# A change to a kernel

A Trainium2 kernel in raw Bass. Each change is traced through the code before it is run; then its result is given, and at the end why.

## The inputs

The reference program's inputs, by name, type and shape:

~~~text
x: float32 [4, 512, 512]
fside_BxS2xS2_0: float32 [4, 512, 512]
ctx_1024: float32 [4, 512, 256]
L0_attn_Wq: float32 [512, 512]
L0_attn_bq: float32 [512]
L0_attn_Wk: float32 [256, 512]
L0_attn_bk: float32 [256]
L0_attn_Wv: float32 [256, 512]
L0_attn_bv: float32 [256]
L0_attn_Wo: float32 [512, 512]
L0_attn_bo: float32 [512]
L0_attn_rand_matrix: float32 [16, 32]
L0_ffn_lut: float32 [16]
L0_ffn_gate_idx: int32 [1376, 512]
L0_ffn_up_idx: int32 [1376, 512]
L0_ffn_down_idx: int32 [512, 1376]
~~~

## The kernel

This version passes the check below. Parts that the changes do not touch are left out, as marked.

~~~python
from contextlib import ExitStack
import numpy as np
import concourse.bass as bass
from concourse import mybir
F32 = mybir.dt.float32
F16 = mybir.dt.float16
BF16 = mybir.dt.bfloat16
I32 = mybir.dt.int32
U16 = mybir.dt.uint16
ALU = mybir.AluOpType
ACT = mybir.ActivationFunctionType
AX = mybir.AxisListType
P = 128
B, S, D = 4, 512, 512
TILES = S // P
KD = D // P
H, HKV, DH = 16, 8, 32
E = DH // 2
HQK = H + HKV
NQK = HQK * DH
NQKV = NQK + HKV * DH
T8 = P // 16
# ... lines 23 to 26 left out
WIDTH = [min(P, HID - P * o) for o in range(OC)]
LUT = 16
WSCALE = 64.0
MAGIC = 1.5 * 2.0 ** 23
# ... lines 31 to 34 left out
TURN = float(np.float32(2 * np.pi * (1 - 4e-7)))
DEC = HID // 4
# ... lines 37 to 77 stand in the diff
        def pb(name, shape, dt):
            return ctx.enter_context(nc.psum_tensor(name, shape, dt))
        def sem(name):
            return ctx.enter_context(nc.semaphore(name))
        wqkv_h = sb("wqkv_h", [P, KD, NQKV], F16)
# ... lines 83 to 86 left out
        gate_l = sb("gate_l", [P, KD, HID], F16)
        up_h = sb("up_h", [P, KD, HID], F16)
        up_l = sb("up_l", [P, KD, HID], F16)
        down_h = sb("down_h", [P, OC, D], F16)
# ... lines 91 to 103 stand in the diff
        phalf = sb("phalf", [P, KD], F32)
        mhalf = sb("mhalf", [P, HQK], F32)
# ... lines 106 to 136 stand in the diff
        bw = sb("bw", [P, TILES * D], F32)
        mixed = sb("mixed", [P, 2, D], F32)
        wrow = sb("wrow", [P, D], F32)
        small = sb("small", [P, 64], F32)
        peak_x, peak_w = mixed[:, 0, :], mixed[:, 1, :]
# ... lines 142 to 160 left out
        sil = ffn_reg[:, OC * D:OC * D + 2 * S].rearrange("p (b s) -> p b s", b=2)
        dec_t = ffn_reg[:, 0:16 * DEC].rearrange("p (b j n) -> p b j n", b=2, j=8)
        dec_bits = ffn_reg[:, 16 * DEC:19 * DEC].bitcast(U16).rearrange("p (b j n) -> p b j n", b=2, j=3)
        dec_i = xbuf[:, 0:2 * DEC].bitcast(I32).rearrange("p (b n) -> p b n", b=2)
# ... lines 165 to 188 stand in the diff
        w_in, lut_ready = [sem("w_in_0"), sem("w_in_1")], sem("lut_ready")
        setup_p, setup_v, setup_a = sem("setup_p"), sem("setup_v"), sem("setup_a")
        cast_done, low_bit, bits_ready = sem("cast_done"), sem("low_bit"), sem("bits_ready")
        pool_pair = sem("pool_pair")
        idx_in = [sem("idx_in_0"), sem("idx_in_1")]
        pairs_done, picked, dec_hi, dec_lo = sem("pairs_done"), sem("picked"), sem("dec_hi"), sem("dec_lo")
        x_in = [sem(f"x_in_{m}") for m in range(TILES)]
        xnat_in, side_in, ctx_in = sem("xnat_in"), sem("side_in"), sem("ctx_in")
        x1_out, x1_back, x2_out = sem("x1_out"), sem("x1_back"), sem("x2_out")
        xres_in = [sem("xres_in_0"), sem("xres_in_1")]
# ... lines 199 to 214 stand in the diff
            sem("peak_ready"), sem("peakT_ready"), sem("ratio_ready"), sem("root_ready"),
            sem("smooth_ready"), sem("srow_ready"))
        steps_ready, quant_ready = sem("steps_ready"), sem("quant_ready")
        xqT_ready, wqT_ready, xqT_done, wqT_done = (
            sem("xqT_ready"), sem("wqT_ready"), sem("xqT_done"), sem("wqT_done"))
# ... lines 220 to 248 left out
                def slot(name, m=0):
                    beside(r, place(name, m), name)
# ... lines 251 to 262 left out
        def first(i):
            return isinstance(i, int) and i == 0
        def dec_target(k):
# ... lines 266 to 270 left out
            cols = slice(D // 2 * a, D // 2 * a + D // 2)
            return down_h[0:WIDTH[o], o, cols], down_l[0:WIDTH[o], o, cols], WIDTH[o], D // 2
        def ffn_bank(n, wide):
# ... lines 274 to 280 stand in the diff
                sp.dma_start(xa[:, m, :], xperm[0, P * m:P * m + P, :]).then_inc(x_in[m], 16)
            sp.dma_start(lut_sb[:], lut.rearrange("(a n) -> a n", a=1).broadcast_to([P, LUT])).then_inc(lut_in, 16)
# ... lines 283 to 296 left out
            for a in range(2):
                sp.dma_start(stage_w[a].rearrange("p (k n) -> p k n", k=2),
                             wqkv.rearrange("(a k p) n -> a p k n", a=2, p=P)[a]).then_inc(w_in[a], 16)
            sp.dma_start(stage_b[:, 0:NQKV], bqkv.rearrange("(a n) -> a n", a=1).broadcast_to([2, NQKV])).then_inc(const_in, 16)
            sp.dma_start(stage_b[:, NQKV:NQKV + D], bo.rearrange("(a n) -> a n", a=1).broadcast_to([2, D])).then_inc(const_in, 16)
            sp.dma_start(rowsel_sb, rowsel).then_inc(const_in, 16)
# ... lines 303 to 311 stand in the diff
                    load_idx(2)
            def decode(k, part):
                if part == 0:
# ... lines 315 to 326 stand in the diff
                        sp.wait_ge(norm_ready[1], TILES * (2 * i - 2) + m + 1)
                        sp.nop(nofuse=True)
                        sp.dma_start(xa[:, m, :], xperm[i, P * m:P * m + P, :]).then_inc(x_in[m], 16)
                slot("stats")
                sp.wait_ge(xT_ready, KD * (i + 1))
                sp.dma_start(xa[:], xnat[i].rearrange("(t p) d -> p t d", p=P)).then_inc(xnat_in, 16)
                slot("norm")
# ... lines 334 to 349 stand in the diff
                    sp.dma_start(x1_dram[i].rearrange("(t p) d -> t p d", p=P)[m], xa[:, m, :]).then_inc(x1_out, 16)
                slot("out")
# ... lines 352 to 358 stand in the diff
                elif step == "w_T" and r == 0:
                    sp.wait_ge(wqT_ready, 2 * i + 1)
                    sp.dma_start(ctx_sb, ctx_w[i].rearrange("(t p) d -> p t d", p=P)).then_inc(ctx_in, 16)
                elif step == "x_T" and r == 1:
# ... lines 363 to 387 left out
                        load_residual(j, m + 2)
            schedule(setup, attention, quant, decode, unit, sp)
# ... lines 390 to 396 stand in the diff
            pool.wait_ge(setup_p, 4)
            def cast(k):
# ... lines 399 to 405 left out
            def pair(k):
# ... lines 407 to 433 left out
            def attention(i, slot):
                def inverse_norms(m):
                    pool.wait_ge(n2_ready, TILES * i + m + 1)
                    nc.gpsimd.tensor_tensor(rn[:], rn[:], mhalf[:], ALU.pow).then_inc(rn_ready, 1)
                rsqrt_rows(0, i + 1)
                slot("stats")
                slot("norm")
# ... lines 441 to 456 stand in the diff
                if step == "norm2":
                    rsqrt_rows(1, 2 * i + 1)
# ... lines 459 to 471 left out
        def _(act):
            nc.scalar.preload_act_table(ACT.Silu)
            def setup(part):
# ... lines 475 to 478 left out
                elif part == 1:
                    act.wait_ge(setup_v, 1)
                    nc.scalar.activation(bias_h[:], stage_b, ACT.Copy).then_inc(setup_a, 1)
                    for a in range(2):
                        act.wait_ge(w_in[a], 16)
                        nc.scalar.activation(wqkv_h[:, 2 * a:2 * a + 2, :].rearrange("p k n -> p (k n)"), stage_w[a], ACT.Copy,
                                             scale=WSCALE).then_inc(setup_a, 1)
                else:
                    act.wait_ge(wo_in, 16)
                    nc.scalar.activation(wo_h[:].rearrange("p k n -> p (k n)"), stage_o, ACT.Copy,
                                         scale=WSCALE).then_inc(setup_a, 1)
            def pair(k, j):
                if k < CHUNKS:
# ... lines 492 to 497 left out
                    nc.scalar.activation(dec_t[0:rows, k % 2, j, 0:w], dec_low[k % 2][0:rows, 0:w], ACT.Identity,
                                         scale=lut_d[0:rows, j:j + 1],
                                         bias=lut_sb[0:rows, 2 * j:2 * j + 1]).then_inc(pairs_done, 1)
# ... lines 501 to 503 left out
            def normalize(a, n, src, dst):
                act.wait_ge(nmr_ready[a], n)
                for m in range(TILES):
                    nc.scalar.activation(dst[:, m, :], src[:, m, :], ACT.Identity, scale=rstd2[a][:, m:m + 1],
                                         bias=nmr2[a][:, m:m + 1]).then_inc(norm_ready[a], 1)
# ... lines 509 to 518 stand in the diff
                for k in range(KD):
                    act.wait_ge(xT_ready, KD * i + k + 1)
                    nc.scalar.activation(xnT[:, 0, k, :], fb[:, k, :], ACT.Copy).then_inc(xT_hi, 1)
                slot("norm")
                squares(0)
# ... lines 524 to 554 stand in the diff
                kd = (KD, KI)[r]
                if step == "norm2":
                    if not first(i):
# ... lines 558 to 581 left out
            def unit(j, u, wide):
                if u < OC:
# ... lines 584 to 587 left out
                    nc.scalar.activation(sil[0:M, u % 2, :], ffn_bank(2 * u, wide)[0:M], ACT.Silu,
                                         scale=1.0 / WSCALE).then_inc(silu_ready, 1)
# ... lines 590 to 595 left out
        def _(dve):
            V = nc.vector
            a_links, q_links = [0], [0]
            def setup(part):
                if part == 0:
                    dve.wait_ge(lut_in, 16)
                    V.tensor_scalar(lut_sb[:], lut_sb[:], WSCALE, None, ALU.mult).then_inc(lut_ready, 1)
                    dve.wait_ge(lut_ready, 1)
                    pairs = lut_sb[:].rearrange("p (j a) -> p a j", a=2)
                    V.tensor_tensor(lut_d[:], pairs[:, 1], pairs[:, 0], ALU.subtract).then_inc(lut_ready, 1)
                    bits(0)
# ... lines 607 to 623 stand in the diff
                        V.scalar_tensor_tensor(out=wqkv_l[:, half, :].rearrange("p k n -> p (k n)"), in0=stage_w[a], scalar=WSCALE,
                                               in1=wqkv_h[:, half, :].rearrange("p k n -> p (k n)"),
                                               op0=ALU.mult, op1=ALU.subtract).then_inc(setup_v, 1)
# ... lines 627 to 670 left out
            def norm_stats(a, i, n, src, link):
                stats, mv = stats2[a], mv2[a]
                if src is not None:
                    for m in range(TILES):
                        if a == 0:
                            dve.wait_ge(x_in[m], 16 * (i + 1))
                        last = V.bn_stats(stats[:, m, :], src[:, m, :])
                    link(i, last)
                else:
                    stats = x1_stats
                dve.nop(nofuse=True)
                for m in range(TILES):
                    last = V.bn_aggr(mv[:, m, :], stats[:, m, :])
# ... lines 684 to 686 left out
                V.scalar_tensor_tensor(out=nmr2[a][:], in0=mv[:, :, 0], scalar=-1.0, in1=rstd2[a][:],
                                       op0=ALU.mult, op1=ALU.mult).then_inc(nmr_ready[a], 1)
            def attention(i, slot):
# ... lines 690 to 705 stand in the diff
                norm_stats(0, i, i + 1, xa, link_a)
                slot("stats")
                for k in range(KD):
# ... lines 709 to 758 stand in the diff
                    if m < TILES:
                        dve.wait_ge(attn_ready, TILES * i + m + 1)
                        V.scalar_tensor_tensor(out=xa[:, m, :], in0=fb[:, m, :], scalar=1.0 / WSCALE, in1=xa[:, m, :],
                                               op0=ALU.mult, op1=ALU.add).then_inc(x1_ready, 1)
# ... lines 763 to 767 left out
            def quant(i, step, r):
                def link(ins):
                    link_q(i, ins)
# ... lines 771 to 839 left out
            def unit(j, u, wide):
# ... lines 841 to 845 left out
                if u > OC:
# ... lines 847 to 849 left out
                    V.scalar_tensor_tensor(out=xres[:, m % 2, :], in0=ffn_bank(m, wide), scalar=1.0 / WSCALE ** 2, in1=xres[:, m % 2, :],
                                           op0=ALU.mult, op1=ALU.add).then_inc(y_done, 1)
            schedule(setup, attention, quant, decode, unit, dve)
        @block.tensor
        def _(pe):
# ... lines 855 to 865 stand in the diff
                    for a, b in ((lh, rh), (lh, rl), (ll, rh)):
                        n += 1
                        last = T.matmul(dst, a, b, start=start and n == 1, stop=stop and n == total)
                return last
            def spread(dst, cols, blocks):
                for k in range(blocks):
                    last = T.matmul(dst[:, P * k:P * k + P], cols[:, k:k + 1].broadcast_to([P, P]), id32[:],
# ... lines 873 to 877 left out
            def attention(i, slot):
                def qkv(m):
                    n = TILES * i + m + 1
                    if m == 0:
# ... lines 882 to 887 stand in the diff
                        T.matmul(fb[:, b, :], ones2[:], bias_h[:, col], start=True, stop=False)
                        last = product(fb[:, b, :], [(xnT[:, 0, k, tok], xnT[:, 1, k, tok], wqkv_h[:, k, col],
                                                      wqkv_l[:, k, col]) for k in range(KD)], start=False)
                    last.then_inc(qkv_ready, 1)
# ... lines 892 to 895 left out
                for k in range(KD):
                    for m in range(TILES):
                        last = T.transpose(fb[:, k, P * m:P * m + P], xa[:, m, P * k:P * k + P], id32[:])
                    last.then_inc(xT_ready, 1)
                slot("norm")
                qkv(0)
# ... lines 902 to 954 stand in the diff
                    row = slice(P * m, P * m + P)
                    T.matmul(fb[:, m, :], ones2[:], bias_h[:, NQKV:NQKV + D], start=True, stop=False)
                    product(fb[:, m, :], [(oT_h[:, c, row], oT_l[:, c, row], wo_h[:, c, :], wo_l[:, c, :])
                                          for c in range(4)], start=False).then_inc(attn_ready, 1)
                slot("out")
            def quant(i, step, r):
                cols, kd = (D, INT)[r], (KD, KI)[r]
                if step == "peaks_T":
# ... lines 963 to 965 left out
                    for b, peak in enumerate((peak_x, peak_w)):
                        for k in range(kd):
                            last = T.transpose(qb[:, b, P * k:P * k + P], peak[:, P * k:P * k + P], id32[:])
# ... lines 969 to 1006 left out
            def unit(j, u, wide):
                if u < OC:
# ... lines 1009 to 1015 left out
                    for w, (wh, wl) in enumerate(((gate_h, gate_l), (up_h, up_l))):
                        last = product(ffn_bank(2 * u + w, wide)[0:WIDTH[u]],
# ... lines 1018 to 1029 left out
def kernel(**inputs):
    import concourse.bacc as bacc
    from concourse.bass_utils import run_bass_kernel_spmd
# ... lines 1033 to 1046 stand in the diff
        "side": host(inputs["fside_BxS2xS2_0"]),
        "ctx_w": host(inputs["ctx_1024"]),
        "wqkv": host(np.concatenate([np.asarray(inputs["L0_attn_Wq"]), np.asarray(inputs["L0_attn_Wk"]),
                                     np.asarray(inputs["L0_attn_Wv"])], axis=0).T),
        "bqkv": host(np.concatenate([np.asarray(inputs["L0_attn_bq"]), np.asarray(inputs["L0_attn_bk"]),
# ... lines 1052 to 1064 stand in the diff
    }
    nc = bacc.Bacc("TRN2", target_bir_lowering=False, num_devices=1)
    args = {k: nc.dram_tensor(k, a.shape, mybir.dt.from_np(a.dtype), kind="ExternalInput").ap()
            for k, a in arrays.items()}
    out = nc.dram_tensor("out", (B, S, D), F32, kind="ExternalOutput").ap()
    decoder_kernel(nc, out=out, **args)
    got = run_bass_kernel_spmd(nc, [arrays], core_ids=[0])
    return got.results[0]["out"]
~~~

## The check

Each version is built for the chip and then run in the instruction-level simulator with its race detector on. The run must end, and the outputs must be finite and agree with the reference within bounds. A version can fail by a data race, a semaphore race, a deadlock, NaN or inf, wrong values, a read of memory that it has not written, or a refusal by the build. The simulator fills memory that was never written with NaN and refuses most reads of bytes that still belong to an earlier tile.

## Change 1, to the kernel above

~~~diff
--- before.py
+++ after.py
@@ -37,41 +37,41 @@
 GU_CHUNKS = 2 * KD * HID // DEC
 CHUNKS = GU_CHUNKS + 2 * OC
 UNITS = OC + 1 + TILES
-A_LINKS = 22
+A_LINKS = 6
 Q_LINKS = 23
-PLACES = ("q_T", "q_split", "angles", "features", "features_half", "features_T", "scores", "scores_split", "mix")
+PLACES = ("rot", "n2", "proj", "angles", "scores", "mask", "mix")
 AFTER = 4 + len(PLACES) * TILES
 BEFORE = -1
 def place(name, m=0):
     return {"stats": 0, "norm": 1, "qkv": 2, "out": AFTER - 1}.get(name, 3 + len(PLACES) * m + (PLACES.index(name) if name in PLACES else 0))
 STEPS = [
-    ("norm2", 0, BEFORE), ("peak_x", 0, place("norm")), ("peak_w", 0, place("q_split", 0)),
-    ("peaks_T", 0, place("features_T", 0)), ("factors", 0, place("features_T", 0)),
+    ("norm2", 0, BEFORE), ("peak_x", 0, place("norm")), ("peak_w", 0, place("n2", 0)),
+    ("peaks_T", 0, place("angles", 0)), ("factors", 0, place("angles", 0)),
     ("spread", 0, place("scores", 0)), ("scale_x", 0, place("scores", 0)), ("scale_w", 0, place("mix", 0)),
-    ("round_x", 0, place("mix", 0)), ("ints_x", 0, place("q_split", 1)), ("round_w", 0, place("q_split", 1)),
-    ("ints_w", 0, place("angles", 1)), ("x_T", 0, place("features_half", 1)), ("w_T", 0, place("scores_split", 1)),
-    ("product_a", 0, place("mix", 1)), ("product_b", 0, place("q_split", 2)), ("peak_x", 1, place("q_split", 2)),
-    ("peak_w", 1, place("features_T", 2)), ("peaks_T", 1, place("scores_split", 2)),
-    ("factors", 1, place("scores_split", 2)), ("spread", 1, place("mix", 2)), ("scale_x", 1, place("mix", 2)),
-    ("scale_w", 1, place("q_split", 3)), ("round_x", 1, place("q_split", 3)), ("ints_x", 1, place("q_split", 3)),
-    ("round_w", 1, place("q_split", 3)), ("ints_w", 1, place("angles", 3)), ("x_T", 1, place("features", 3)),
-    ("w_T", 1, place("features_T", 3)), ("product_a", 1, place("scores", 3)), ("product_b", 1, place("mix", 3)),
+    ("round_x", 0, place("mix", 0)), ("ints_x", 0, place("n2", 1)), ("round_w", 0, place("n2", 1)),
+    ("ints_w", 0, place("proj", 1)), ("x_T", 0, place("angles", 1)), ("w_T", 0, place("mask", 1)),
+    ("product_a", 0, place("mix", 1)), ("product_b", 0, place("n2", 2)), ("peak_x", 1, place("n2", 2)),
+    ("peak_w", 1, place("angles", 2)), ("peaks_T", 1, place("mask", 2)),
+    ("factors", 1, place("mask", 2)), ("spread", 1, place("mix", 2)), ("scale_x", 1, place("mix", 2)),
+    ("scale_w", 1, place("n2", 3)), ("round_x", 1, place("n2", 3)), ("ints_x", 1, place("n2", 3)),
+    ("round_w", 1, place("n2", 3)), ("ints_w", 1, place("proj", 3)), ("x_T", 1, place("proj", 3)),
+    ("w_T", 1, place("angles", 3)), ("product_a", 1, place("scores", 3)), ("product_b", 1, place("mix", 3)),
     ("norm3", 0, place("mix", 3)), ("u_T_a", 0, place("out")), ("u_T_b", 0, AFTER)]
 UNIT_PLACE = [
-    BEFORE, place("stats"), place("qkv"), place("q_split", 0), place("features_T", 0), place("scores_split", 0),
-    place("q_split", 1), place("features_T", 1), place("scores_split", 1), place("q_split", 2),
-    place("scores_split", 2), place("mix", 2), place("angles", 3), place("scores_split", 3), place("mix", 3),
+    BEFORE, place("stats"), place("qkv"), place("n2", 0), place("angles", 0), place("mask", 0),
+    place("n2", 1), place("angles", 1), place("mask", 1), place("n2", 2),
+    place("mask", 2), place("mix", 2), place("proj", 3), place("mask", 3), place("mix", 3),
     place("out")]
 PARTS = 3
 SETUP_AT = (BEFORE, place("norm"), place("scores", 0))
 DECODE_AT = [
-    {"before": 0, "stats": 3, "norm": 3, "qkv": 3, "q_T": 1, "q_split": 2, "angles": 3, "features": 1,
-     "features_half": 1, "features_T": 1, "scores": 1, "scores_split": 3, "mix": 3, "out": 5, "after": 3},
-    {"before": 7, "stats": 3, "norm": 3, "qkv": 3, "q_T": 1, "q_split": 2, "angles": 1, "features": 1,
-     "features_half": 3, "features_T": 1, "scores": 1, "scores_split": 3, "mix": 2, "out": 6, "after": 0},
+    {"before": 0, "stats": 3, "norm": 3, "qkv": 3, "rot": 2, "n2": 3, "proj": 3, "angles": 2,
+     "scores": 1, "mask": 3, "mix": 2, "out": 5, "after": 3},
+    {"before": 7, "stats": 3, "norm": 3, "qkv": 3, "rot": 2, "n2": 2, "proj": 2, "angles": 3,
+     "scores": 1, "mask": 3, "mix": 2, "out": 6, "after": 0},
 ]
-def decoder_kernel(nc, xperm, xnat, side, ctx_w, wqkv, bqkv, wo, bo, rt, lut, gidx, uidx, didx,
-                   cosT, sinT, mask, ident, rowsel, out):
+def decoder_kernel(nc, xperm, xnat, side, ctx_w, wqkv, bqkv, wo, bo, rcos, rsin, lut, gidx, uidx, didx,
+                   cosT, sinT, mask, ident, rowsel, rsign, quarter, out):
     with ExitStack() as ctx:
         def sb(name, shape, dt):
             return ctx.enter_context(nc.sbuf_tensor(name, shape, dt))
@@ -91,13 +91,16 @@
         down_l = sb("down_l", [P, OC, D], F16)
         bias_h = sb("bias_h", [2, NQKV + D], F16)
         ones2 = sb("ones2", [2, P], F16)
-        rbd_h = sb("rbd_h", [P, 4 * E], F16)
-        rbd_l = sb("rbd_l", [P, 4 * E], F16)
+        rc_sb = sb("rc_sb", [P, P], F32)
+        rs_sb = sb("rs_sb", [P, P], F32)
+        rsign_sb = sb("rsign_sb", [P, 1], F32)
+        quarter_sb = sb("quarter_sb", [1, P], F32)
+        quarter_h = sb("quarter_h", [1, P], F16)
+        row1 = sb("row1", [1, 512], F16)
         cos_sb = sb("cos_sb", [P, TILES, DH], F32)
         sin_sb = sb("sin_sb", [P, TILES, DH], F32)
         mask_sb = sb("mask_sb", [P, 4], F32)
         id32 = sb("id32", [P, P], F32)
-        id16 = sb("id16", [P, P], F16)
         idb = sb("idb", [P, P], BF16)
         lut_sb = sb("lut_sb", [P, LUT], F32)
         lut_d = sb("lut_d", [P, LUT // 2], F32)
@@ -106,31 +109,26 @@
         xa = sb("xa", [P, TILES, D], F32)
         xnT = sb("xnT", [P, 2, KD, S], F16)
         rn = sb("rn", [P, HQK], F32)
-        region = sb("region", [P, 9216], F32)
+        region = sb("region", [P, 7936], F32)
         at = [0]
         def carve(words, dt=F32):
             a = region[:, at[0]:at[0] + words]
             at[0] += words
-            assert at[0] <= 9216, at
+            assert at[0] <= 7936, at
             return a if dt == F32 else a.bitcast(dt)
-        qc = carve(NQK).rearrange("p (h d) -> p h d", h=HQK)
-        qs = carve(NQK).rearrange("p (h d) -> p h d", h=HQK)
-        turns = carve(NQK).rearrange("p (h s e) -> p h s e", h=HQK, s=2)
-        sq = turns.rearrange("p h s e -> p h (s e)")
-        wrapped = carve(NQK).rearrange("p (h s e) -> p h s e", h=HQK, s=2)
-        feat = region[:, 0:2 * NQK].bitcast(F16).rearrange("p (h a f) -> p h a f", h=HQK, a=4)
-        feat_q, feat_k = feat[:, 0:H], feat[:, H:HQK]
-        qT_h = carve(NQK // 2, F16).rearrange("p (b t) -> p b t", b=HQK // 4)
-        qT_l = carve(NQK // 2, F16).rearrange("p (b t) -> p b t", b=HQK // 4)
-        fqT = carve(H * P // 2, F16).rearrange("p (h t) -> p h t", h=H)
-        fkT = carve(HKV * P // 2, F16)
+        def heads(a):
+            return a.rearrange("p (h d) -> p h d", h=HQK)
+        sq = carve(NQK).rearrange("p (h d) -> p h d", h=HQK)
+        qn = carve(NQK)
+        qT = carve(NQK)
+        qcos = carve(NQK)
+        qsin = carve(NQK)
+        whole = carve(NQK)
+        feat = qn
         am = carve(512)
-        am_h = carve(256, F16)
-        am_l = carve(256, F16)
         vtok = carve(256)
-        vrel = carve(256).rearrange("p (t d) -> p t d", t=T8)
-        v_h = carve(128, F16).rearrange("p (t d) -> p t d", t=T8)
-        v_l = carve(128, F16).rearrange("p (t d) -> p t d", t=T8)
+        vrel = carve(512).rearrange("p (b t d) -> p b t d", b=2, t=T8)
+        assert at[0] == 5888
         oT_h = carve(1024, F16).rearrange("p (c r) -> p c r", c=4)
         oT_l = carve(1024, F16).rearrange("p (c r) -> p c r", c=4)
         bx = sb("bx", [P, TILES * D], F32)
@@ -165,24 +163,20 @@
         dec_low = [xbuf[:, 2 * DEC:5 * DEC // 2].bitcast(U16), ffn_reg[:, 19 * DEC:20 * DEC - DEC // 2].bitcast(U16)]
         dec_cast = xbuf[:, 5 * DEC // 2:3 * DEC].bitcast(U16)
         stage_w = (bx[:], bw[:])
-        stage_o = region[:, 7168:7168 + KD * D]
+        stage_o = region[:, 5888:5888 + KD * D]
         stage_b = region[0:2, 0:NQKV + D]
         rowsel_sb = region[0:2, NQKV + D:NQKV + D + 1]
-        stage_r = wrow[:, 0:4 * E]
         fb = pb("fb", [P, 4, 512], F32)
         qb = pb("qb", [P, 2, 512], F32)
         cb = pb("cb", [P, 2, 512], F32)
         fbf = fb[:].rearrange("p b n -> p (b n)")
         qk_psum = fbf[:, 0:NQK].rearrange("p (h d) -> p h d", h=HQK)
         v_psum = fbf[:, NQK:NQKV]
-        qT_psum = fbf[:, 1024:1024 + NQK].rearrange("p (b t) -> p b t", b=HQK // 4)
-        proj_psum = fb[:, 2, 0:HQK * E].rearrange("p (h e) -> p h e", h=HQK)
-        fqT_psum = fb[:, 2, :].bitcast(F16).rearrange("p (h t) -> p h t", h=H // 2)
-        fkT_psum = fb[:, 3, :].bitcast(F16).rearrange("p (g t) -> p g t", g=HKV)
-        score_psum = fb[:, 3, :]
-        mix_psum = fb[:, 2, :].rearrange("p (t h c) -> p t h c", t=T8, h=H)
+        turn_psum = fbf[:, 1024:1024 + NQK]
+        score_psum = fb[:, 2, :]
+        mix_psum = fb[:, 3, :].rearrange("p (t h c) -> p t h c", t=T8, h=H)
         intsT_psum = qb[:].rearrange("p b n -> p (b n)").bitcast(BF16).rearrange("p (k s) -> p k s", k=4)
-        vscr = nc.dram_tensor("vscr", (TILES, P, HKV * DH), F32, kind="Internal").ap()
+        vscr = nc.dram_tensor("vscr", (TILES, 4, HKV, DH, DH), F32, kind="Internal").ap()
         x1_dram = nc.dram_tensor("x1_dram", (B, S, D), F32, kind="Internal").ap()
         x2_dram = nc.dram_tensor("x2_dram", (B, S, D), F32, kind="Internal").ap()
         const_in, wo_in, r_in, lut_in = sem("const_in"), sem("wo_in"), sem("r_in"), sem("lut_in")
@@ -199,16 +193,13 @@
         var_ready, rstd_ready, nmr_ready, norm_ready = (
             [sem(f"{n}_{a}") for a in "aq"] for n in ("var_ready", "rstd_ready", "nmr_ready", "norm_ready"))
         xT_ready, xT_hi, xT_lo = sem("xT_ready"), sem("xT_hi"), sem("xT_lo")
-        qkv_ready, sq_ready, v_ready, rope_parts, rot_ready, n2_ready, rn_ready = (
-            sem("qkv_ready"), sem("sq_ready"), sem("v_ready"), sem("rope_parts"), sem("rot_ready"),
-            sem("n2_ready"), sem("rn_ready"))
-        qT_ready, qT_hi, qT_lo = sem("qT_ready"), sem("qT_hi"), sem("qT_lo")
-        proj_ready, turns_ready, sine_ready, feat_hi, feat_ready = (
-            sem("proj_ready"), sem("turns_ready"), sem("sine_ready"), sem("feat_hi"), sem("feat_ready"))
-        fT_ready, fT_rest, fkT_ready, fqT_done, fkT_done = (
-            sem("fT_ready"), sem("fT_rest"), sem("fkT_ready"), sem("fqT_done"), sem("fkT_done"))
-        score_ready, masked, am_hi, am_lo = sem("score_ready"), sem("masked"), sem("am_hi"), sem("am_lo")
-        v_out, v_back, v_hi, v_lo = sem("v_out"), sem("v_back"), sem("v_hi"), sem("v_lo")
+        qkv_ready, sq_ready, v_ready, n2_ready, rn_ready = (
+            sem("qkv_ready"), sem("sq_ready"), sem("v_ready"), sem("n2_ready"), sem("rn_ready"))
+        qn_ready, qT_ready, qcos_ready, qsin_ready = sem("qn_ready"), sem("qT_ready"), sem("qcos_ready"), sem("qsin_ready")
+        turn_ready, whole_ready, part_ready, feat_ready = (
+            sem("turn_ready"), sem("whole_ready"), sem("part_ready"), sem("feat_ready"))
+        score_ready, masked = sem("score_ready"), sem("masked")
+        v_out, v_back = sem("v_out"), [sem("v_back_0"), sem("v_back_1")]
         mix_ready, o_hi, o_lo = sem("mix_ready"), sem("o_hi"), sem("o_lo")
         attn_ready, x1_ready, x1_stats_ready = sem("attn_ready"), sem("x1_ready"), sem("x1_stats_ready")
         peak_ready, peakT_ready, ratio_ready, root_ready, smooth_ready, srow_ready = (
@@ -274,7 +265,9 @@
             n = n % (4 if wide else 2)
             return cb[:, n, :] if n < 2 else fb[:, n, :]
         def o_rows(oT, m):
-            return oT.rearrange("p c (h t) -> p t h c", h=H)[:, T8 * m:T8 * m + T8]
+            return oT.rearrange("p c (h t) -> p c h t", h=H)[:, :, :, T8 * m:T8 * m + T8]
+        def mix_rows():
+            return mix_psum.rearrange("p t h c -> p c h t")
         @block.sync
         def _(sp):
             for m in range(TILES):
@@ -303,9 +296,10 @@
             sp.dma_start(cos_sb[:], cosT).then_inc(const_in, 16)
             sp.dma_start(sin_sb[:], sinT).then_inc(const_in, 16)
             sp.dma_start(mask_sb[:], mask).then_inc(const_in, 16)
-            sp.wait_ge(setup_p, 1)
-            for b in range(4):
-                sp.dma_start(stage_r[DH * b:DH * b + DH, E * b:E * b + E], rt).then_inc(r_in, 16)
+            sp.dma_start(rc_sb[:], rcos).then_inc(r_in, 16)
+            sp.dma_start(rs_sb[:], rsin).then_inc(r_in, 16)
+            sp.dma_start(rsign_sb[:], rsign).then_inc(r_in, 16)
+            sp.dma_start(quarter_sb[:], quarter).then_inc(r_in, 16)
             sp.dma_start(stage_o.rearrange("p (k n) -> p k n", k=KD), wo.rearrange("(k p) n -> p k n", p=P)).then_inc(wo_in, 16)
             def setup(part):
                 if part == 0:
@@ -315,12 +309,17 @@
                     load_idx(k + 3)
             def attention(i, slot):
                 def relayout(m):
-                    sp.wait_ge(v_ready, TILES * i + m + 1)
-                    sp.dma_start(vscr[m], vtok).then_inc(v_out, 16)
-                    sp.wait_ge(v_out, 16 * (TILES * i + m + 1))
-                    if m or not first(i):
-                        sp.wait_ge(v_lo, TILES * i + m)
-                    sp.dma_start(vrel, vscr[m].rearrange("(t r) (g d) -> (r g) t d", t=T8, g=HKV)).then_inc(v_back, 16)
+                    n = TILES * i + m + 1
+                    sp.wait_ge(v_ready, n)
+                    for q in range(4):
+                        sp.dma_start(vscr[m, q].rearrange("g x d -> x g d"), vtok[DH * q:DH * q + DH].rearrange(
+                            "p (g d) -> p g d", g=HKV)).then_inc(v_out, 16)
+                    sp.wait_ge(v_out, 64 * n)
+                    sp.nop(nofuse=True)
+                    if m >= 2 or not first(i):
+                        sp.wait_ge(mix_ready, n - 2)
+                    sp.nop(nofuse=True)
+                    sp.dma_start(vrel[:, m % 2], vscr[m].rearrange("q g (c t) d -> (q g c) t d", c=4)).then_inc(v_back[m % 2], 16)
                 if not first(i):
                     sp.wait_ge(x1_out, 16 * TILES * i)
                     for m in range(TILES):
@@ -334,16 +333,14 @@
                 relayout(0)
                 slot("qkv")
                 for m in range(TILES):
-                    slot("q_T", m)
-                    slot("q_split", m)
-                    slot("angles", m)
-                    slot("features", m)
-                    slot("features_half", m)
-                    slot("features_T", m)
+                    slot("rot", m)
                     if m + 1 < TILES:
                         relayout(m + 1)
+                    slot("n2", m)
+                    slot("proj", m)
+                    slot("angles", m)
                     slot("scores", m)
-                    slot("scores_split", m)
+                    slot("mask", m)
                     slot("mix", m)
                 for m in range(TILES):
                     sp.wait_ge(x1_ready, TILES * i + m + 1)
@@ -352,7 +349,7 @@
             def quant(i, step, r):
                 if step == "norm2":
                     if first(i):
-                        sp.wait_ge(setup_v, 9)
+                        sp.wait_ge(setup_v, 8)
                     else:
                         sp.wait_ge(uT_ready, KD * i)
                     sp.dma_start(bw4, side[i].rearrange("(t p) d -> p t d", p=P)).then_inc(side_in, 16)
@@ -390,7 +387,7 @@
             sp.wait_ge(out_done, 16 * TILES * B)
         @block.gpsimd
         def _(pool):
-            nc.gpsimd.memset(stage_r, 0.0).then_inc(setup_p, 1)
+            nc.gpsimd.memset(row1[:], 1.0).then_inc(setup_p, 1)
             nc.gpsimd.memset(ones2[:], 1.0).then_inc(setup_p, 1)
             nc.gpsimd.memset(phalf[:], 0.5).then_inc(setup_p, 1)
             nc.gpsimd.memset(mhalf[:], -0.5).then_inc(setup_p, 1)
@@ -441,16 +438,20 @@
                 inverse_norms(0)
                 slot("qkv")
                 for m in range(TILES):
-                    slot("q_T", m)
-                    slot("q_split", m)
-                    slot("angles", m)
-                    slot("features", m)
-                    slot("features_half", m)
-                    slot("features_T", m)
+                    n = TILES * i + m + 1
+                    pool.wait_ge(qT_ready, n)
+                    if m or not first(i):
+                        pool.wait_ge(turn_ready, n - 1)
+                    nc.gpsimd.tensor_tensor(heads(qsin), heads(qT), sin_sb[:, m, :].unsqueeze(1).broadcast_to([P, HQK, DH]),
+                                            ALU.mult).then_inc(qsin_ready, 1)
+                    slot("rot", m)
                     if m + 1 < TILES:
                         inverse_norms(m + 1)
+                    slot("n2", m)
+                    slot("proj", m)
+                    slot("angles", m)
                     slot("scores", m)
-                    slot("scores_split", m)
+                    slot("mask", m)
                     slot("mix", m)
                 slot("out")
             def quant(i, step, r):
@@ -509,10 +510,10 @@
             def attention(i, slot):
                 def squares(m):
                     n = TILES * i + m + 1
-                    act.wait_ge(rope_parts, n)
+                    act.wait_ge(qkv_ready, n)
                     nc.scalar.activation(sq, qk_psum, ACT.Square).then_inc(sq_ready, 1)
                     if m or not first(i):
-                        act.wait_ge(v_out, 16 * (n - 1))
+                        act.wait_ge(v_out, 64 * (n - 1))
                     nc.scalar.activation(vtok, v_psum, ACT.Copy, scale=1.0 / WSCALE).then_inc(v_ready, 1)
                 normalize(0, i + 1, xa, xa)
                 slot("stats")
@@ -524,31 +525,20 @@
                 slot("qkv")
                 for m in range(TILES):
                     n = TILES * i + m + 1
-                    act.wait_ge(qT_ready, n)
-                    nc.scalar.activation(qT_h, qT_psum, ACT.Copy).then_inc(qT_hi, 1)
-                    slot("q_T", m)
-                    slot("q_split", m)
-                    act.wait_ge(turns_ready, n)
-                    nc.scalar.activation(turns, wrapped, ACT.Sin, scale=-TURN).then_inc(sine_ready, 1)
-                    act.wait_ge(sine_ready, n)
-                    nc.scalar.activation(feat[:, :, 0, :], turns.rearrange("p h s e -> p h (s e)"), ACT.Copy).then_inc(feat_hi, 1)
-                    slot("angles", m)
-                    act.wait_ge(v_back, 16 * n)
-                    nc.scalar.activation(v_h, vrel, ACT.Copy).then_inc(v_hi, 1)
-                    slot("features", m)
-                    act.wait_ge(fkT_ready, n)
-                    nc.scalar.activation(fkT.rearrange("p (u c g) -> p g u c", g=HKV, c=4),
-                                         fkT_psum.rearrange("p g (u c) -> p g u c", c=4), ACT.Copy).then_inc(fkT_done, 1)
-                    slot("features_half", m)
-                    slot("features_T", m)
+                    slot("rot", m)
                     if m + 1 < TILES:
                         squares(m + 1)
-                    act.wait_ge(masked, n)
-                    nc.scalar.activation(am_h, am, ACT.Copy).then_inc(am_hi, 1)
+                    slot("n2", m)
+                    act.wait_ge(turn_ready, n)
+                    nc.scalar.activation(whole, turn_psum, ACT.Copy, bias=MAGIC).then_inc(whole_ready, 1)
+                    slot("proj", m)
+                    act.wait_ge(part_ready, n)
+                    nc.scalar.activation(feat, whole, ACT.Sin, scale=-TURN).then_inc(feat_ready, 1)
+                    slot("angles", m)
                     slot("scores", m)
-                    slot("scores_split", m)
+                    slot("mask", m)
                     act.wait_ge(mix_ready, n)
-                    nc.scalar.activation(o_rows(oT_h, m), mix_psum, ACT.Copy).then_inc(o_hi, 1)
+                    nc.scalar.activation(o_rows(oT_h, m), mix_rows(), ACT.Copy).then_inc(o_hi, 1)
                     slot("mix", m)
                 slot("out")
             def quant(i, step, r):
@@ -607,17 +597,14 @@
                 elif part == 1:
                     dve.wait_ge(const_in, 16 * 7)
                     V.tensor_scalar(stage_b, stage_b, WSCALE, None, ALU.mult).then_inc(setup_v, 1)
-                    V.tensor_copy(id16[:], id32[:]).then_inc(setup_v, 1)
                     V.tensor_copy(idb[:], id32[:]).then_inc(setup_v, 1)
                     dve.wait_ge(r_in, 64)
-                    V.tensor_scalar(stage_r, stage_r, float(1 / (2 * np.pi)), None, ALU.mult).then_inc(setup_v, 1)
-                    dve.wait_ge(setup_v, 4)
-                    V.tensor_copy(rbd_h[:], stage_r).then_inc(setup_v, 1)
+                    V.tensor_scalar(rc_sb[:], rc_sb[:], float(1 / (2 * np.pi)), None, ALU.mult).then_inc(setup_v, 1)
+                    V.tensor_scalar(rs_sb[:], rs_sb[:], rsign_sb[:], float(1 / (2 * np.pi)), ALU.mult, ALU.mult).then_inc(setup_v, 1)
+                    V.tensor_copy(quarter_h[:], quarter_sb[:]).then_inc(setup_v, 1)
                     dve.wait_ge(setup_a, 1)
                     V.scalar_tensor_tensor(out=bias_h[:], in0=bias_h[:], scalar=rowsel_sb, in1=stage_b,
                                            op0=ALU.mult, op1=ALU.add).then_inc(setup_v, 1)
-                    dve.wait_ge(setup_v, 6)
-                    V.tensor_tensor(rbd_l[:], stage_r, rbd_h[:], ALU.subtract).then_inc(setup_v, 1)
                     for a in range(2):
                         dve.wait_ge(setup_a, 2 + a)
                         half = slice(2 * a, 2 * a + 2)
@@ -690,16 +677,8 @@
                 a_links[0] = 0
                 def link(ins):
                     link_a(i, ins)
-                def rope(m):
+                def norms(m):
                     n = TILES * i + m + 1
-                    dve.wait_ge(qkv_ready, n)
-                    cosm = cos_sb[:, m, :].unsqueeze(1).broadcast_to([P, HQK, DH])
-                    sinm = sin_sb[:, m, :].unsqueeze(1).broadcast_to([P, HQK, DH])
-                    V.tensor_tensor(qc, qk_psum, cosm, ALU.mult)
-                    V.tensor_tensor(qs[:, :, 0:E], qk_psum[:, :, E:DH], sinm[:, :, 0:E], ALU.mult)
-                    V.tensor_tensor(qs[:, :, E:DH], qk_psum[:, :, 0:E], sinm[:, :, E:DH], ALU.mult).then_inc(rope_parts, 1)
-                    dve.wait_ge(rope_parts, n)
-                    V.tensor_tensor(qc, qc, qs, ALU.add).then_inc(rot_ready, 1)
                     dve.wait_ge(sq_ready, n)
                     link(V.tensor_reduce(rn[:], sq, AX.X, ALU.add))
                     V.tensor_scalar(rn[:], rn[:], (WSCALE * EPS_NORM) ** 2, None, ALU.max).then_inc(n2_ready, 1)
@@ -709,50 +688,38 @@
                     dve.wait_ge(xT_hi, KD * i + k + 1)
                     V.tensor_tensor(xnT[:, 1, k, :], fb[:, k, :], xnT[:, 0, k, :], ALU.subtract).then_inc(xT_lo, 1)
                 slot("norm")
-                rope(0)
+                norms(0)
                 slot("qkv")
                 for m in range(TILES):
                     n = TILES * i + m + 1
-                    slot("q_T", m)
-                    dve.wait_ge(qT_hi, n)
-                    V.tensor_tensor(qT_l, qT_psum, qT_h, ALU.subtract).then_inc(qT_lo, 1)
-                    slot("q_split", m)
-                    dve.wait_ge(proj_ready, n)
                     dve.wait_ge(rn_ready, n)
-                    link(V.tensor_tensor(turns[:, :, 0, :], proj_psum, rn[:].unsqueeze(2).broadcast_to([P, HQK, E]), ALU.mult))
-                    link(V.tensor_scalar(turns[:, :, 1, :], turns[:, :, 0, :], 0.25, None, ALU.add))
-                    link(V.tensor_scalar(wrapped, turns, MAGIC, None, ALU.add))
-                    flat = "p h s e -> p (h s e)"
-                    V.scalar_tensor_tensor(out=wrapped.rearrange(flat), in0=wrapped.rearrange(flat), scalar=MAGIC,
-                                           in1=turns.rearrange(flat), op0=ALU.subtract, op1=ALU.subtract).then_inc(turns_ready, 1)
+                    dve.wait_ge(v_ready, n)
+                    V.tensor_tensor(heads(qn), qk_psum, rn[:].unsqueeze(2).broadcast_to([P, HQK, DH]), ALU.mult).then_inc(qn_ready, 1)
+                    dve.wait_ge(qn_ready, n)
+                    if m or not first(i):
+                        dve.wait_ge(qsin_ready, n - 1)
+                    V.transpose(qT, qn).then_inc(qT_ready, 1)
+                    dve.wait_ge(qT_ready, n)
+                    if m or not first(i):
+                        dve.wait_ge(turn_ready, n - 1)
+                    V.tensor_tensor(heads(qcos), heads(qT), cos_sb[:, m, :].unsqueeze(1).broadcast_to([P, HQK, DH]),
+                                    ALU.mult).then_inc(qcos_ready, 1)
+                    slot("rot", m)
+                    if m + 1 < TILES:
+                        norms(m + 1)
+                    slot("n2", m)
+                    dve.wait_ge(whole_ready, n)
+                    V.scalar_tensor_tensor(out=whole, in0=whole, scalar=MAGIC, in1=turn_psum,
+                                           op0=ALU.subtract, op1=ALU.subtract).then_inc(part_ready, 1)
+                    slot("proj", m)
                     slot("angles", m)
-                    dve.wait_ge(feat_hi, n)
-                    sines = turns.rearrange("p h s e -> p h (s e)")
-                    V.tensor_tensor(feat_q[:, :, 2, :], sines[:, 0:H], feat_q[:, :, 0, :], ALU.subtract)
-                    link(V.tensor_tensor(feat_k[:, :, 1, :], sines[:, H:HQK], feat_k[:, :, 0, :], ALU.subtract))
-                    pair = feat_q.rearrange("p h (b a) f -> p h b a f", a=2)
-                    V.tensor_copy(pair[:, :, :, 1, :], pair[:, :, :, 0, :])
-                    V.tensor_copy(feat_k[:, :, 2:4, :], feat_k[:, :, 0:2, :]).then_inc(feat_ready, 1)
-                    dve.wait_ge(v_hi, n)
-                    V.tensor_tensor(v_l, vrel, v_h, ALU.subtract).then_inc(v_lo, 1)
-                    slot("features", m)
-                    dve.wait_ge(fT_ready, n)
-                    V.tensor_copy(fqT[:, 0:H // 2, :], fqT_psum).then_inc(fqT_done, 1)
-                    slot("features_half", m)
-                    dve.wait_ge(fT_rest, n)
-                    V.tensor_copy(fqT[:, H // 2:H, :], fqT_psum).then_inc(fqT_done, 1)
-                    slot("features_T", m)
-                    if m + 1 < TILES:
-                        rope(m + 1)
                     dve.wait_ge(score_ready, n)
                     V.tensor_tensor(am.rearrange("p (x c) -> p x c", c=4), score_psum.rearrange("p (x c) -> p x c", c=4),
                                     mask_sb[:].unsqueeze(1).broadcast_to([P, P, 4]), ALU.mult).then_inc(masked, 1)
                     slot("scores", m)
-                    dve.wait_ge(am_hi, n)
-                    V.tensor_tensor(am_l, am, am_h, ALU.subtract).then_inc(am_lo, 1)
-                    slot("scores_split", m)
+                    slot("mask", m)
                     dve.wait_ge(o_hi, n)
-                    V.tensor_tensor(o_rows(oT_l, m), mix_psum, o_rows(oT_h, m), ALU.subtract).then_inc(o_lo, 1)
+                    V.tensor_tensor(o_rows(oT_l, m), mix_rows(), o_rows(oT_h, m), ALU.subtract).then_inc(o_lo, 1)
                     slot("mix", m)
                 dve.wait_ge(xnat_in, 16 * (i + 1))
                 for m in range(TILES + 1):
@@ -855,11 +822,11 @@
             T = nc.tensor
             def setup(part):
                 if part == 1:
-                    pe.wait_ge(setup_v, 9)
+                    pe.wait_ge(setup_v, 8)
                     pe.wait_ge(setup_a, 3)
                     pe.wait_ge(setup_p, 4)
                 elif part == 2:
-                    pe.wait_ge(setup_v, 10)
+                    pe.wait_ge(setup_v, 9)
             def product(dst, parts, start=True, stop=True):
                 n, total = 0, 3 * len(parts)
                 for lh, ll, rh, rl in parts:
@@ -882,6 +849,7 @@
                         pe.wait_ge(xT_lo, KD * (i + 1))
                     else:
                         pe.wait_ge(v_ready, n - 1)
+                        pe.wait_ge(qn_ready, n - 1)
                     tok = slice(P * m, P * m + P)
                     for b in range(2):
                         col = slice(512 * b, 512 * b + 512)
@@ -902,53 +870,41 @@
                 slot("qkv")
                 for m in range(TILES):
                     n = TILES * i + m + 1
-                    pe.wait_ge(rot_ready, n)
+                    slot("rot", m)
+                    if m + 1 < TILES:
+                        qkv(m + 1)
+                    slot("n2", m)
+                    pe.wait_ge(qcos_ready, n)
+                    pe.wait_ge(qsin_ready, n)
                     if m:
                         pe.wait_ge(o_lo, n - 1)
-                    for b in range(HQK // 4):
-                        last = T.transpose(qT_psum[:, b, :], qc[:, 4 * b:4 * b + 4, :].rearrange("p h d -> p (h d)"), id32[:])
-                    last.then_inc(qT_ready, 1)
-                    slot("q_T", m)
-                    slot("q_split", m)
-                    pe.wait_ge(qT_lo, n)
-                    for b in range(HQK // 4):
-                        last = product(fb[:, 2, 64 * b:64 * b + 64], [(qT_h[:, b, :], qT_l[:, b, :], rbd_h[:], rbd_l[:])])
-                    last.then_inc(proj_ready, 1)
-                    if m + 1 < TILES:
-                        qkv(m + 1)
-                    slot("angles", m)
-                    slot("features", m)
+                    pe.nop(nofuse=True)
+                    for lo, hi in ((0, 512), (512, NQK)):
+                        T.matmul(turn_psum[:, lo:hi], quarter_h[:], row1[:, 0:hi - lo], start=True, stop=False)
+                        T.matmul(turn_psum[:, lo:hi], rc_sb[:], qcos[:, lo:hi], start=False, stop=False)
+                        last = T.matmul(turn_psum[:, lo:hi], rs_sb[:], qsin[:, lo:hi], start=False, stop=True)
+                    last.then_inc(turn_ready, 1)
+                    slot("proj", m)
                     pe.wait_ge(feat_ready, n)
-                    for h in range(H // 2):
-                        last = T.transpose(fqT_psum[:, h, :], feat_q[:, h].rearrange("p a f -> p (a f)"), id16[:])
-                    last.then_inc(fT_ready, 1)
-                    for g in range(HKV):
-                        last = T.transpose(fkT_psum[:, g, :], feat_k[:, g].rearrange("p a f -> p (a f)"), id16[:])
-                    last.then_inc(fkT_ready, 1)
-                    slot("features_half", m)
-                    pe.wait_ge(fqT_done, 2 * n - 1)
-                    for h in range(H // 2):
-                        last = T.transpose(fqT_psum[:, h, :], feat_q[:, H // 2 + h].rearrange("p a f -> p (a f)"), id16[:])
-                    last.then_inc(fT_rest, 1)
-                    slot("features_T", m)
-                    pe.wait_ge(fqT_done, 2 * n)
-                    pe.wait_ge(fkT_done, n)
-                    for t in range(T8):
-                        for q in range(4):
-                            u = 4 * t + q
-                            last = T.matmul(score_psum[DH * q:DH * q + DH, 64 * t:64 * t + 64], fkT[:, DH * u:DH * u + DH],
-                                            fqT[:, :, 4 * u:4 * u + 4], start=True, stop=True)
-                    last.then_inc(score_ready, 1)
-                    slot("scores", m)
-                    slot("scores_split", m)
-                    pe.wait_ge(v_lo, n)
-                    pe.wait_ge(am_lo, n)
                     pe.nop(nofuse=True)
                     for t in range(T8):
                         for q in range(4):
-                            r, x = slice(DH * q, DH * q + DH), slice(64 * t, 64 * t + 64)
-                            last = product(fb[r, 2, x], [(v_h[r, t, :], v_l[r, t, :], am_h[r, x], am_l[r, x])])
+                            r = slice(DH * q, DH * q + DH)
+                            last = T.matmul(score_psum[r, 64 * t:64 * t + 64], feat[r, H * DH + t:NQK:T8],
+                                            feat[r, t:H * DH:T8], start=True, stop=True)
+                    last.then_inc(score_ready, 1)
+                    slot("angles", m)
+                    slot("scores", m)
+                    pe.wait_ge(v_back[m % 2], 16 * (TILES // 2 * i + m // 2 + 1))
+                    pe.wait_ge(masked, n)
+                    pe.nop(nofuse=True)
+                    for t in range(T8):
+                        for q in range(4):
+                            r = slice(DH * q, DH * q + DH)
+                            last = T.matmul(fb[r, 3, 64 * t:64 * t + 64], vrel[r, m % 2, t, :], am[r, 64 * t:64 * t + 64],
+                                            start=True, stop=True)
                     last.then_inc(mix_ready, 1)
+                    slot("mask", m)
                     slot("mix", m)
                 pe.wait_ge(o_lo, TILES * (i + 1))
                 for m in range(TILES):
@@ -1033,14 +989,20 @@
     def host(a):
         return np.ascontiguousarray(np.asarray(a))
     x = host(inputs["x"])
-    order = np.arange(S).reshape(S // 16, 4, 4).transpose(0, 2, 1).reshape(-1)
+    order = np.arange(S).reshape(TILES, T8, 4, 4).transpose(0, 3, 2, 1).reshape(-1)
     inv_freq = (1.0 / np.float32(10000.0) ** (np.arange(0, DH, 2, dtype=np.float32) / np.float32(DH))).astype(np.float32)
     freqs = np.arange(S, dtype=np.float32)[:, None] * inv_freq[None, :]
     emb = np.concatenate([freqs, freqs], axis=1).astype(np.float32)
-    sign = np.where(np.arange(DH) < E, -1.0, 1.0).astype(np.float32)
+    rt = np.asarray(inputs["L0_attn_rand_matrix"]).T
+    rt2 = np.concatenate([rt, rt], axis=1)
+    def blocks(a):
+        big = np.zeros((P, P), a.dtype)
+        for q in range(4):
+            big[DH * q:DH * q + DH, DH * q:DH * q + DH] = a
+        return big
     def table(a):
-        return host(a.astype(np.float32)[order].reshape(TILES, P, DH).transpose(1, 0, 2))
-    token = np.arange(P) // HKV % 4
+        return host(a.astype(np.float32)[order].reshape(TILES, 4, DH, DH).transpose(1, 3, 0, 2).reshape(P, TILES, DH))
+    token = np.arange(P) % 4
     arrays = {
         "xperm": host(x[:, order, :]),
         "xnat": x,
@@ -1052,13 +1014,16 @@
                                      np.asarray(inputs["L0_attn_bv"])])),
         "wo": host(np.asarray(inputs["L0_attn_Wo"]).T),
         "bo": host(inputs["L0_attn_bo"]),
-        "rt": host(np.asarray(inputs["L0_attn_rand_matrix"]).T),
+        "rcos": host(blocks(rt2)),
+        "rsin": host(blocks(np.concatenate([rt2[E:DH], rt2[0:E]], axis=0))),
+        "rsign": host(np.where(np.arange(P) % DH < E, 1.0, -1.0).astype(np.float32).reshape(P, 1)),
+        "quarter": host((np.arange(P) % DH >= E).astype(np.float32).reshape(1, P) / 4.0),
         "lut": host(inputs["L0_ffn_lut"]),
         "gidx": host(np.asarray(inputs["L0_ffn_gate_idx"]).T),
         "uidx": host(np.asarray(inputs["L0_ffn_up_idx"]).T),
         "didx": host(np.asarray(inputs["L0_ffn_down_idx"]).T),
         "cosT": table(np.cos(emb)),
-        "sinT": table(np.sin(emb) * sign),
+        "sinT": table(np.sin(emb)),
         "mask": host((token[:, None] == np.arange(4)[None, :]).astype(np.float32) / 16.0),
         "ident": np.eye(P, dtype=np.float32),
         "rowsel": np.array([[0.0], [-1.0]], np.float32),
~~~

### Trace

1. The diff in its order.
 - Constants: `A_LINKS` 22 to 6; `PLACES` becomes seven names; `STEPS`, `UNIT_PLACE` and `DECODE_AT` are renamed to match.
 - SBUF: `rbd_*` and `id16` go; `rc_sb`, `rs_sb`, `rsign_sb`, `quarter_sb`, `quarter_h`, `row1` come; `region` shrinks to 7936 words and is recarved, with `feat = qn`.
 - PSUM: `turn_psum` takes banks 2 and 3, scores bank 2, mix bank 3.
 - `vscr` is reshaped, `vrel` gets two halves, and `v_back` becomes two semaphores.
 - SP: four constant loads on `r_in`, four stores per `relayout`, `setup_v` 8. Pool: `row1` memset and `qsin`.
 - ACT: `squares`, `whole`, `feat`, o_hi. DVE: setup, `norms`, `qn`, `qT`, `qcos`, the fraction, mask, o_lo. PE: turn, score and mix matmuls.
 - Host: `order`, tables, `blocks`, `rsign`, `quarter`, `token`.

2. Carving. Six blocks of `NQK` = 768 make 4608; `am` brings 5120, `vtok` 5376, `vrel` 5888, which meets `assert at[0] == 5888`. Two 1024-word `oT` blocks end at 7936. `stage_o` is 5888 to 7936. Removed SBUF (5120 bytes of region, plus three small tensors) exceeds what is added, about 2.8 KiB, so space closes.

3. Places and links. `AFTER` = 4 + 28 = 32, the last mix is 3 + 21 + 6 = 30, and "out" is 31. `STEPS` never goes backward. The decode sum per tile stays 16 in the first row and 15 in the second. Links were 5 per tile, 20, leaving 2 outside; one is printed in `norm_stats`, and the other can lie in lines 684-686, which are left out. Now 4 + 2 = 6, in agreement.

4. Setup counts. `setup_v` is raised by `stage_b` (1), `idb` (2), `rc_sb` (3), `rs_sb` (4), `quarter_h` (5), `bias_h` (6) and two `wqkv_l` (8); the next is 9. PE waits 8 and 9, SP 8. The `const_in` total is untouched, and `r_in` 64 is four loads. The removed `setup_p` wait guarded only `stage_r`, which is gone. `row1` is Pool's first of four increments and PE waits `setup_p` 4.

5. Can staging be overwritten early? `stage_b` lies under `sq` and `qn`, `rowsel_sb` at the first word of `qT`. ACT writes `sq` after `qkv_ready` 1, and PE's first qkv follows its wait for `setup_v` 8, past the `bias_h` instruction. `stage_o` lies under `oT_*`; the first o_hi waits `mix_ready` 1, and PE issues mix after slot "scores", where its setup waits `setup_v` 9. Both are closed.

6. Banks 0 and 1. `squares` now waits `qkv_ready` in place of `rope_parts`. Could DVE read the same bank at that time? DVE waits `rn_ready` and `v_ready`, and ACT raises `v_ready` after both reads. PE's next qkv waits `v_ready` n-1 and `qn_ready` n-1. No two engines meet there.

7. Banks 2 and 3, tile n. PE turn waits `o_lo` n-1; ACT reads, raises `whole_ready`; DVE reads, raises `part_ready`; ACT sines, raises `feat_ready`; PE overwrites bank 2 with scores; DVE masks; PE writes bank 3; ACT o_hi, then DVE o_lo. Each hand-over has a wait. For m = 0 the `if m:` skips `o_lo`, but `qcos_ready` n lies on DVE behind `xT_lo`, after reading all four transposed banks. The turn groups open once per bank with `start=True`: columns 0 to 511 in bank 2, 512 to 767 in bank 3.

8. Is `feat = qn` a hazard? ACT writes `feat` n after `part_ready` n, which DVE issues after waiting `qT_ready` n, so the transpose has read `qn`. DVE writes `qn` n+1 after it waited `score_ready` n in the mask step, so PE has read `feat`. For `qT`, the next transpose waits `qsin_ready` n-1; the `qcos` read completed before `turn_ready` n-1. `qcos` and `qsin` writes wait `turn_ready` n-1. `whole` is rewritten only after turn n, behind `o_lo` n-1 and so behind the old sine.

9. V path. Four stores raise `v_out` to 64n; SP waits all of it, and ACT waits 64(n-1) before rewriting `vtok`. The load into half m%2 waits `mix_ready` n-2: for i=0, m=2, n=3 that is 1, tile 0; for i=1, m=0, n=5 that is 3, tile 2, same half. PE waits `v_back[m % 2]` at 16(2i + m//2 + 1): 16, 16, 32, 32, then 48. A second load on one semaphore starts only after PE met the first. The Trainium skill warns about two DMAs in flight sharing a semaphore; for `v_out` only the full total is awaited and the next set is issued later, which meets that.

10. Deadlock. SP's `relayout(m+1)` follows slot "rot" and needs `v_ready` n+1, hence PE qkv(m+1), also after "rot", needing `qn_ready` n, which DVE raises before "rot". Pool's qsin needs `qT_ready` n, before "rot" too. Its pow for m+1, the DVE norms and the ACT squares all stand after "rot". `mix_ready` n-1, wanted by SP there, was issued in the previous tile. No cycle.

11. Values: order. s = (m, t, a, b) becomes (m, b, a, t), so q = b and position x = 8a + t. The Trainium skill says the DVE transpose works on independent 32×32 blocks, so `qT[32q+d, 32h+x]` holds `qn[32q+x, 32h+d]`. The cosine table is (q, d, tile, x), matching. Key columns `512+t:768:8` give (g, c), query columns `t:512:8` give (h, c); score partition is 4g + c, and `token` is `% 4`. `vrel` partition is (q, g, c), matching. Mix columns are (t, h, c), which `mix_rows` permutes.

12. Values: rotation. For d < 16 the sine part carries rt[d+16] with plus; for d ≥ 16, rt[d-16] with minus; `rsin` and `rsign` say that, and the sine halves are equal. `quarter` adds 0.25 to the upper features. `whole` rounds by `MAGIC`, DVE leaves minus the fraction, and `-TURN` restores the sign within ±π.

13. Legality. Pool touches SBUF only. DVE's fraction has one PSUM input. Row tile q writes quadrant q alone, so the row-tile collision the Trainium skill describes (one bank × quadrant) does not arise. `activation(..., ACT.Copy, bias=MAGIC)` uses an immediate, which the skill's scale-and-bias form allows. fp32 operands with 32-row tiles and the strided `feat` slices are not shown refused.

14. Weighing. No fault is found. The riskiest new access is ACT's `feat` write over `qn`, closed by `act.wait_ge(part_ready, n)` and DVE's `score_ready` wait. Residual doubt lies in builder treatment of the Copy bias and the fp32 tiled matmuls. The forecast is that it passes.

Verdict before the run: it passes the check (chance of passing: 77 in 100).

### Result

The version passed the check. It also gave the right result on a Trainium2 chip.

## Why change 1 passed

A near version failed with a data race:

~~~text
PsumBankConflict: PSUM bank conflict (core 0): DVE READ(fb) and the earlier Activation READ(fb) both use PSUM bank 1, partitions 0-31, and nothing orders them: the earlier instruction is Activation instruction #34 and engine DVE is only synchronized with Activation instructions through #33.
Prior Instruction I-1372 : ACT Activation out=[dt.float32@region_set+5120:[[7936, 128], [1, 256]]] in=[dt.float32@fb_set+768:[[2048, 128], [1, 256]], 0, 0.015625, 0] func=ActivationFunctionType.Copy  update:S[v_ready]++1
[cut]
~~~

From that version to this one:

~~~diff
--- before.py
+++ after.py
@@ -316,4 +316,5 @@
                             "p (g d) -> p g d", g=HKV)).then_inc(v_out, 16)
                     sp.wait_ge(v_out, 64 * n)
+                    sp.nop(nofuse=True)
                     if m >= 2 or not first(i):
                         sp.wait_ge(mix_ready, n - 2)
@@ -693,4 +694,5 @@
                     n = TILES * i + m + 1
                     dve.wait_ge(rn_ready, n)
+                    dve.wait_ge(v_ready, n)
                     V.tensor_tensor(heads(qn), qk_psum, rn[:].unsqueeze(2).broadcast_to([P, HQK, DH]), ALU.mult).then_inc(qn_ready, 1)
                     dve.wait_ge(qn_ready, n)
@@ -885,4 +887,5 @@
                     slot("proj", m)
                     pe.wait_ge(feat_ready, n)
+                    pe.nop(nofuse=True)
                     for t in range(T8):
                         for q in range(4):
~~~

The place where the near version broke is PSUM bank 1. `v_psum` is `fbf[:, NQK:NQKV]`, words 768 to 1023, and `qk_psum` is words 0 to 767, so both touch bank 1 (words 512 to 1023). In `squares`, ACT runs the Square (`sq_ready`) and then the `vtok` copy (`v_ready`). DVE's `qn` multiply reads `qk_psum`. Its `rn_ready` wait reaches back through Pool and `n2_ready` only to `sq_ready`, so it says nothing about the later `vtok` read. `dve.wait_ge(v_ready, n)` closes that gap.

The near version lacked that line. It also lacked two `nop` lines, on SP and PE, which the message does not name. Its message names the pair: `DVE READ(fb)` against the `Activation READ(fb)` of I-1372, the Copy reading `fb_set+768` and raising `v_ready`, with DVE "only synchronized with Activation instructions through #33". That DVE read is likely the `qn` multiply, the instruction behind the added wait.

In the kernel before the change, `squares` waited `rope_parts`, so ACT read these banks after DVE had; the change removed that wait.

The deciding rule is in the message and on the Trainium skill's PSUM page, which agree: two engines on one bank and quadrant collide, reads against reads included. This version ran correctly on the chip; no chip run of the near version is shown.

The trace in hindsight. The forecast was right. Step 6 decided it: it asked whether DVE could read the bank while ACT does, and closed it with `rn_ready` and `v_ready`, the latter raised after both ACT reads. The near run confirms that `rn_ready` alone does not suffice. Step 14 ranked the `feat` write over `qn` as riskiest, while the failure shown lay in step 6's place. Step 3 placed a link in left-out lines 684-686, a guess, and the slot order in steps 5 and 10 rests on the left-out `schedule`. The result settles the doubts of steps 13 and 14: the Copy with `bias=MAGIC` and the fp32 tiled matmuls are accepted and right on the chip.

To carry over. When a change removes a wait that made one engine read a PSUM bank after another, trace the new wait chain to the last instruction on the other engine that touches that bank, even if both only read and use different columns.
